# A change to a kernel

A Trainium2 kernel in raw Bass. Each change is traced through the code before it is run; then its result is given, and at the end why.

## The inputs

From the reference program:

~~~python
kernel_name = 'mk_gnn_preln_d4_gnn_r8_a6dd3f'
~~~

The reference program's inputs, by name, type and shape:

~~~text
x: float32 [6250, 64]
src: int32 [200000]
dst: int32 [200000]
edge_attr_16: float32 [200000, 16]
edge_attr_32: float32 [200000, 32]
L0_gnn_W_msg: float32 [2, 144, 128]
L0_gnn_b_msg: float32 [2, 128]
L0_gnn_W_ih: float32 [2, 192, 128]
L0_gnn_W_hh: float32 [2, 192, 64]
L0_gnn_b_ih: float32 [2, 192]
L0_gnn_b_hh: float32 [2, 192]
L1_gnn_W1: float32 [64, 128]
L1_gnn_b1: float32 [128]
L1_gnn_W2: float32 [128, 64]
L1_gnn_b2: float32 [64]
L2_gnn_W_l: float32 [64, 64]
L2_gnn_b_l: float32 [64]
L2_gnn_W_r: float32 [64, 64]
L2_gnn_W_e: float32 [16, 64]
L2_gnn_b_e: float32 [64]
L3_gnn_W1: float32 [64, 160]
L3_gnn_b1: float32 [64]
L3_gnn_W2: float32 [64, 64]
L3_gnn_b2: float32 [64]
L3_gnn_w_ih: float32 [192, 64]
L3_gnn_w_hh: float32 [192, 64]
L3_gnn_b_ih: float32 [192]
L3_gnn_b_hh: float32 [192]
~~~

## The kernel

This version passes the check below. Parts that the changes do not touch are left out, as marked.

~~~python
import concourse.bass as bass
from concourse import mybir
from contextlib import ExitStack
P = 128
N = 6250
E = 200000
H = 64
F16, F32 = 16, 32
NT = -(-N // P)
TB = 4
NB = -(-NT // TB)
NTP = NB * TB
# ... lines 13 to 48 left out
CHB = CH + 5
# ... lines 50 to 55 left out
HX = H + 2 + E16W
# ... lines 57 to 69 left out
def gnn(nc, D, out):
    with ExitStack() as ctx:
# ... lines 72 to 75 left out
        def sem(name):
            return ctx.enter_context(nc.semaphore(name))
# ... lines 78 to 87 left out
        amat = [a.bitcast(f8).rearrange("p (s d) -> p s d", d=P) for a in amat_w]
# ... lines 89 to 134 left out
        W = {k: sb("sb_" + k, list(a.shape)) for k, a in D.items() if k[0] == "w"}
        scr = sb("scr", [P, 3 * CHP])
        hsp = [a.bitcast(bf16).rearrange("p (t f) -> p t f", f=3 * H) for a in (scr[:, 0:NT * 3 * H // 2], hsp_odd)]
# ... lines 138 to 144 left out
        VR = 4
# ... lines 146 to 233 left out
        msg_h = msg_w.bitcast(bf16).rearrange("p (q n k f w) -> p q n k f w", q=DEEP, k=3, f=H, w=2)[:, :, :, :, :, 1]
        net_used = [0]
        def net_part():
            net_used[0] += DEEP * GC * P // 2
            assert net_used[0] <= TC
            return arena[:, net_used[0] - DEEP * GC * P // 2:net_used[0]]
        masks = net_part().bitcast(bf16).rearrange("p (q d j) -> p q d j", q=DEEP, j=GC)
        onehotT = net_part().bitcast(bf16).rearrange("p (q e) -> p q e", q=DEEP)
        dst_rows = net_part().bitcast(bf16).rearrange("p (q e) -> p q e", q=DEEP)
        e32t = net_part()[0:2 * F32, :].rearrange("p (q e) -> p q e", q=DEEP)
        drel = sb("drel", [P, 4, GC], i16)
        gath_w = late_part(GC * 3 * H // 2)
        gath = parts3(gath_w)
        qblk = gath_w[:, 0:TB * H].rearrange("p (n f) -> p n f", f=H)
        qsp = hsp[1]
        hstage = late_part3(TB, HX)
        hT = late_part(TB * P)[0:HX, :]
        uT_odd = aT
        hT_odd = late[0:HX, 0:TB * P]
        rz = late_part3(TB, 2 * H)
        rest0 = late_part3(TB, H)
        rest1 = late_part3(TB, H)
        ps_all = ps("ps_all", [P, 8, 512])
        ps_front = ps_all[:, 0:3, :]
        ps_back = ps_all[:, 3:6, :]
        ps_flat = ps_all[:, :, :].rearrange("p b c -> p (b c)")
        ps_sums = ps_flat[:, 0:NT * SLOT].rearrange("p (t c) -> p t c", c=SLOT)[:, :, 0:3 * E16W]
        ps_zz = ps_front[:, 0:2, :]
        ps_t = ps_front[:, 2, :]
        ps_a = ps_back[:, 0, :]
        ps_m = ps_back[:, 1, :]
        ps_acc = ps_back[:, 2, :]
        ps_z = [ps_zz[:, 0, :], ps_zz[:, 1, :]]
        ps_g_odd = ps_zz[:, :, :].rearrange("p b (c f) -> p (b c) f", f=256)
        ps_g = ps_all[:, 6:8, :].rearrange("p b (c f) -> p (b c) f", f=256)
        ps_d = ps_all[:, 6:8, :]
        ps_pq = ps_acc[:, :].rearrange("p (n f) -> p n f", f=2 * H)
        edge_z = [z[:, :, 0:2 * 3 * H].rearrange("p b (c k f) -> p b c k f", c=2, k=3) for z in (ps_front, ps_back)]
        bank_w = [ps_z[0], ps_z[1], ps_t, ps_a]
        bank_c = [ps_t, ps_a, ps_m]
        FIRST = 4 * 512
        bank_d = [ps_flat[:, FIRST + b * 512:FIRST + b * 512 + 3 * HW] for b in range(2)]
        table = nc.dram_tensor("table", (NT * P, 3 * H), bf16).ap()
        ptable = nc.dram_tensor("ptable", (NT * P, H), f32).ap()
        a_dram = nc.dram_tensor("a_dram", (NT, P, TC // 4), f32).ap()
        low_dram = nc.dram_tensor("low_dram", (CHP * P,), bf16).ap()
        dst_dram = nc.dram_tensor("dst_dram", (P, CHP // 2), f32).ap()
        itiles_dram = nc.dram_tensor("itiles_dram", (P, P * SC // 2), f32).ap()
        vis_dram = nc.dram_tensor("vis_dram", (1, VW * 6 + GL), f32).ap()
        sums_dram = nc.dram_tensor("sums_dram", (P, NT * HW), f32).ap()
        s_x = sem("s_x")
        s_load = sem("s_load")
        s_cst = sem("s_cst")
        s_cum = sem("s_cum")
        s_rel = sem("s_rel")
        s_mask = sem("s_mask")
        s_ones = sem("s_ones")
        s_cumd = sem("s_cumd")
        s_mm = sem("s_mm")
        s_dst = sem("s_dst")
        s_edge = sem("s_edge")
        s_zero = sem("s_zero")
        s_bnd = sem("s_bnd")
        s_bndf = sem("s_bndf")
        s_tab = sem("s_tab")
        s_wsem = sem("s_wsem")
        s_keys = sem("s_keys")
        s_woh = [sem(f"s_woh{i}") for i in range(GS)]
        s_win = sem("s_win")
        s_winf = [sem(f"s_winf{i}") for i in range(GF)]
        s_at = [sem("s_at0"), sem("s_at1")]
        s_ast = [sem("s_ast0"), sem("s_ast1")]
        s_atf = [sem("s_atf0"), sem("s_atf1")]
        s_build = sem("s_build")
        s_al = [sem(f"s_al{j}") for j in range(4)]
        s_alf = [sem(f"s_alf{j}") for j in range(4)]
        s_or = sem("s_or")
        s_d = sem("s_d")
        s_df = sem("s_df")
# ... lines 313 to 318 stand in the diff
        s_pool = sem("s_pool")
        s_sq = sem("s_sq")
        s_sqd = sem("s_sqd")
        s_oh = sem("s_oh")
        s_ohT = sem("s_ohT")
        s_seg = [sem(f"s_seg{b}") for b in range(TH)]
        s_e16 = sem("s_e16")
        s_e3 = sem("s_e3")
        s_e2 = sem("s_e2")
        s_st = sem("s_st")
        s_last = sem("s_last")
        s_lg = sem("s_lg")
        s_lgd = sem("s_lgd")
        s_hrdy = sem("s_hrdy")
        s_tw = sem("s_tw")
        s_twd = sem("s_twd")
        s_idx = sem("s_idx")
        s_g = [sem(f"s_g{j}") for j in range(GC)]
        s_gf = [sem(f"s_gf{b}") for b in range(TH)]
        s_acc = sem("s_acc")
        s_accf = sem("s_accf")
        s_et = [sem(f"s_et{q}") for q in range(DEEP)]
        s_db = [sem(f"s_db{q}") for q in range(DEEP)]
        s_sg = sem("s_sg")
        s_done = sem("s_done")
        s_vt = sem("s_vt")
        s_cols = sem("s_cols")
        s_ge = sem("s_ge")
        s_rows = sem("s_rows")
        s_dl = sem("s_dl")
        s_low = sem("s_low")
        s_lowd = sem("s_lowd")
        s_row = [sem(f"s_row{r}") for r in range(RING)]
        s_land = sem("s_land")
        s_free = sem("s_free")
        s_y = sem("s_y")
        s_z = sem("s_z")
        s_r1 = sem("s_r1")
        s_rl = sem("s_rl")
        s_aux = sem("s_aux")
        s_park = sem("s_park")
        s_side = sem("s_side")
        s_xl = sem("s_xl")
        s_dn = sem("s_dn")
        s_red = sem("s_red")
        s_dfr = sem("s_dfr")
        s_so = sem("s_so")
        s_sof = sem("s_sof")
        s_sl = sem("s_sl")
        s_wc = sem("s_wc")
        s_wcd = sem("s_wcd")
        s_stg = sem("s_stg")
        s_tp = sem("s_tp")
        s_stgf = sem("s_stgf")
        s_uT = sem("s_uT")
        s_hT = sem("s_hT")
        s_a = sem("s_a")
        s_aT = sem("s_aT")
        s_gt = sem("s_gt")
        s_gtf = sem("s_gtf")
        s_rz = sem("s_rz")
        s_rzf = sem("s_rzf")
        s_cd = sem("s_cd")
        s_cdd = sem("s_cdd")
        s_th = sem("s_th")
        s_hb = sem("s_hb")
        s_qf = sem("s_qf")
        s_hst = sem("s_hst")
        s_pq = sem("s_pq")
        s_pt = sem("s_pt")
        s_out = sem("s_out")
        def upper(a):
            return a.bitcast(bf16).rearrange("p n (f w) -> p n f w", w=2)[:, :, :, 1]
        def bc(ap2, n):
            return ap2.unsqueeze(2).broadcast_to([ap2.shape[0], ap2.shape[1], n])
        def first_chunk(eng, lo, g, size=GC, last=CH + GC - 1):
            return nc.s_assert_within(eng.snap(lo + g * size), 0, last, skip_runtime_bounds_check_because=
                                      "the last group starts at or below this chunk")
        def visits(eng, block, first, last):
            lim = [(0, PAD_C), (0, PAD_C), (0, NT - 1), (0, NT - 1), (1, NG), (0, PAD_C)]
            _, vals = nc.values_load_multi_w_load_instructions(
                visit_tab[0:1, ds(block, 1), first:last, :].rearrange("o b a w -> o (b a w)"), engines=[eng.engine],
# ... lines 401 to 411 left out
        def all_visits(eng, first, last, visit):
            for n, regs in enumerate(visits(eng, 0, first, last)):
                visit(n, n, *regs)
            with eng.Fori(1, NV // 4 - 1) as i:
                for m, regs in enumerate(visits(eng, i, first, last)):
                    visit(None, m, *regs)
            for n0 in (NV // 4 * 4 - 4, NV // 4 * 4):
                for m, regs in enumerate(visits(eng, n0 // 4, first, last)):
# ... lines 420 to 446 left out
        def _(sp):
# ... lines 448 to 491 left out
            with sp.Fori(1, NT // 2) as i:
# ... lines 493 to 503 left out
            def dense():
                with sp.Fori(0, NT // 4) as i:
# ... lines 506 to 515 left out
            def write_table(k):
                sp.dma_start(table.rearrange("(t p) f -> p t f", p=P), hsp[k % 2][:, :, :]).then_inc(s_tw, 16)
# ... lines 518 to 559 left out
            with sp.Fori(1, NG // RING) as i:
# ... lines 561 to 570 left out
        def _(pool):
            pool.memset(vcol_h[:, 0:1], 1.0)
            pool.iota(pcol_i[:, :], [[0, 1]], base=0, channel_multiplier=1)
            pool.iota(cidx_i, [[1, CHP]], base=1, channel_multiplier=0).then_inc(s_cst, 1)
            for s in (s_gtf, s_rzf, s_accf, s_df, s_dfr, s_sof, *s_gf, *s_seg, *s_woh, *s_winf, *s_atf, *s_alf, s_qf):
                pool.sem_inc(s, 1)
            for s in (s_df, s_dfr, s_sof):
                pool.sem_inc(s, 1)
            pool.memset(ident[:, :], 0.0).then_inc(s_pool, 1)
            pool.wait_ge(s_pool, 1)
            pool.sem_inc(s_pool, -1)
            pool.affine_select(out=ident[:, :], in_=ident[:, :], compare_op=ALU.not_equal, fill=1.0,
                               base=0, pattern=[[-1, P]], channel_multiplier=1)
            pool.memset(ident_h[:, :], 0.0).then_inc(s_pool, 1)
            pool.wait_ge(s_pool, 1)
            pool.sem_inc(s_pool, -1)
            pool.affine_select(out=ident_h[:, :], in_=ident_h[:, :], compare_op=ALU.not_equal, fill=1.0,
                               base=0, pattern=[[-1, P]], channel_multiplier=1)
            pool.memset(later[:, :], 0.0).then_inc(s_pool, 1)
            pool.wait_ge(s_pool, 1)
            pool.sem_inc(s_pool, -1)
            pool.affine_select(out=later[:, :], in_=later[:, :], compare_op=ALU.is_ge, fill=-1.0,
                               base=0, pattern=[[1, P]], channel_multiplier=-1)
            pool.memset(ones_sq[:, :], 1.0)
            pool.memset(zeros[:, :], 0.0)
            pool.memset(zrow_h[:, :], 0.0)
            pool.memset(ones_c[:, :], 1.0).then_inc(s_ones, 1)
            pool.memset(flag[:, :], 0)
            pool.memset(deg[:, :], 0.0).then_inc(s_zero, 1)
            pool.wait_ge(s_tab, 1)
            pool.sem_inc(s_tab, -1)
            pool.wait_ge(s_e16, 16)
            for n in range(NV):
                pool.wait_ge(s_e2, n + 1)
                pool.tensor_tensor(eparts[:, n % VR, 2, :, :], eparts[:, n % VR, 1, :, :], eparts_h[:, n % VR, 1, :, :],
                                   ALU.subtract).then_inc(s_e3, 1)
            pool.wait_ge(s_last, 1)
            pool.sem_inc(s_last, -1)
            for t in range(NT):
                pool.indirect_dma_start(last_rows[:, t, :], None, D["e16"],
                                        bass.IndirectOffsetOnAxis(ap=last_i[:, t:t + 1], axis=0)).then_inc(s_lg, 16)
            pool.wait_ge(s_lg, 16 * NT)
            pool.sem_inc(s_lgd, 1)
            def spread():
                pool.wait_ge(s_twd, 1)
                pool.sem_inc(s_twd, -1)
                with pool.Fori(0, NT) as t:
                    lo, ng = load_range(pool, t)
                    with pool.Fori(0, ng) as g:
                        c = first_chunk(pool, lo, g)
                        for b in range(TH):
                            pool.wait_ge(s_gf[b], 1)
                            pool.sem_inc(s_gf[b], -1)
                            pool.tensor_copy(idx_st[:, 2 * b:2 * b + 2], src_i[:, ds(c + 2 * b, 2)]).then_inc(s_idx, 1)
                            pool.wait_ge(s_idx, 1)
                            pool.sem_inc(s_idx, -1)
                            for j in (2 * b, 2 * b + 1):
                                pool.indirect_dma_start(
                                    gath[:, j, :], None, table,
                                    bass.IndirectOffsetOnAxis(ap=idx_st[:, j:j + 1], axis=0)).then_inc(s_g[j], 16)
            pool.wait_ge(s_flag, 1)
            pool.sem_inc(s_flag, -1)
            big = pool.value_load(flag[0:1, 0:1], min_val=0, max_val=1)
            def after(ins):
                ins.then_inc(s_pool, 1)
                pool.wait_ge(s_pool, 1)
                pool.sem_inc(s_pool, -1)
            def split_block(parts, n):
                pool.wait_ge(s_hb, 1)
                pool.sem_inc(s_hb, -1)
                r0, r1 = rest0[:, 0:n, :], rest1[:, 0:n, :]
                after(pool.tensor_copy(r0, qblk[:, 0:n, :]))
                pool.sem_inc(s_qf, 1)
                after(pool.tensor_copy(parts[:, :, 0:H], r0))
                after(pool.tensor_tensor(r1, r0, parts[:, :, 0:H], ALU.subtract))
                after(pool.tensor_copy(parts[:, :, H:2 * H], r1))
                after(pool.tensor_tensor(r0, r1, parts[:, :, H:2 * H], ALU.subtract))
                after(pool.tensor_copy(parts[:, :, 2 * H:3 * H], r0))
            def split_blocks(k):
# ... lines 650 to 655 stand in the diff
                if k < 4:
                    pool.sem_inc(s_hrdy, 1)
            pool.wait_ge(s_side, 80)
            for k in range(5):
                with pool.If(big):
                    spread()
                split_blocks(k)
            pool.wait_ge(s_twd, 1)
            pool.sem_inc(s_twd, -1)
            pool.sem_inc(s_free, RING)
            for g in range(NG):
                pool.wait_ge(s_free, 1)
                pool.sem_inc(s_free, -1)
                for j in range(GC):
                    pool.indirect_dma_start(
                        grow[:, g % RING, j, :], None, ptable,
                        bass.IndirectOffsetOnAxis(ap=src_i[:, g * GC + j:g * GC + j + 1], axis=0)).then_inc(s_row[g % RING], 16)
        @block.scalar
        def _(act):
            def norm():
                act.wait_ge(s_sq, 1)
                act.sem_inc(s_sq, -1)
                act.activation(norm_sq, norm_c, ACT.Square).then_inc(s_sqd, 1)
                act.wait_ge(s_sq, 1)
                act.sem_inc(s_sq, -1)
                act.activation(rstd[:, :], rstd[:, :], ACT.Sqrt).then_inc(s_sqd, 1)
            def copy_uT(to=uT):
                act.wait_ge(s_tp, 1)
                act.sem_inc(s_tp, -1)
                act.sem_inc(s_stgf, 1)
                act.copy(to[:, :], ps_t[:, :]).then_inc(s_uT, 1)
            def copy_hT(to=hT):
                act.copy(to[:, :], ps_m[0:HX, :]).then_inc(s_hT, 1)
            def sigmoid(g):
                act.wait_ge(s_gt, 1)
                act.sem_inc(s_gt, -1)
                act.wait_ge(s_rzf, 1)
                act.sem_inc(s_rzf, -1)
                act.activation(rz[:, :, :], g[:, :, H:3 * H], ACT.Sigmoid).then_inc(s_rz, 1)
            def gates(g):
                sigmoid(g)
                tanh()
            def tanh():
                act.wait_ge(s_cd, 1)
                act.sem_inc(s_cd, -1)
                act.activation(cand[:, :, :], cand[:, :, :], ACT.Tanh).then_inc(s_th, 1)
            def gru():
                act.preload_act_table(ACT.Sigmoid)
                def turned(b):
                    copy_uT((uT, uT_odd)[b % 2])
                    copy_hT((hT, hT_odd)[b % 2])
                turned(0)
                turned(1)
                for b in range(NB):
                    sigmoid((ps_g, ps_g_odd)[b % 2])
                    if b + 2 < NB:
                        turned(b + 2)
                    tanh()
            def split(parts, rows, rest, scale=1.0):
                for i in range(len(SPLIT)):
                    t0, t1 = SPLIT[i]
                    if i == 0:
                        act.wait_ge(s_sp1, 1)
                        act.sem_inc(s_sp1, -1)
                    act.activation(parts[:, t0:t1, 0:H], rows[:, t0:t1, :], ACT.Copy, scale=scale).then_inc(s_sp2, 1)
                for p in (1, 2):
                    for t0, t1 in SPLIT:
                        act.wait_ge(s_sp1, 1)
                        act.sem_inc(s_sp1, -1)
                        act.activation(parts[:, t0:t1, p * HW:p * HW + H], rest[:, t0:t1, :],
                                       ACT.Copy).then_inc(s_sp2, 1)
            act.preload_act_table(ACT.Copy)
            act.wait_ge(s_tab, 1)
            act.sem_inc(s_tab, -1)
            act.wait_ge(s_e16, 16)
            def features(n, c, t):
                if n >= VR:
                    act.wait_ge(s_st, n - VR + 1)
# ... lines 734 to 754 left out
            def tile_keys(before, b):
                lo, n = load_range(act, before, (6, 7))
                with act.Fori(0, n) as g:
# ... lines 758 to 761 left out
            def build_tile(b):
# ... lines 763 to 766 left out
                for w in range(WT):
# ... lines 768 to 770 left out
                    act.activation(amat[b][:, :, w * DW:(w + 1) * DW],
# ... lines 772 to 779 left out
            with act.Fori(0, NT // 2) as i:
# ... lines 781 to 790 left out
            for b in range(NB):
# ... lines 792 to 808 left out
            with act.Fori(1, NB):
# ... lines 810 to 816 left out
            with act.Fori(0, NB):
# ... lines 818 to 820 left out
            with act.Fori(0, NB):
# ... lines 822 to 832 left out
            with act.Fori(1, NB):
# ... lines 834 to 851 left out
        def _(pe):
            def zero_acc(stop):
                return pe.matmul(ps_acc[:, 0:3 * H], zrow_h[0:1, 0:P], zrow_h[0:1, 0:3 * H], start=not stop, stop=stop)
            def spread(k):
                total = pe.value_load(tile_tab[0:1, NT:NT + 1, 2], min_val=0, max_val=NT * GMAX)
                first = pe.snap(total * k * big)
                with pe.Fori(0, NT) as t:
                    (ng,) = load_range(pe, t, (1,))
                    before = pe.value_load(tile_tab[0:1, ds(t, 1), 2:3].rearrange("o w a -> o (w a)"), min_val=0, max_val=NT * GMAX)
                    pe.wait_ge(s_accf, 1)
                    pe.sem_inc(s_accf, -1)
                    zero_acc(False)
                    def add(g):
                        landed = pe.snap((first + before + g + 1) * 16)
                        for b in range(TH):
                            pe.wait_ge(s_oh, 1)
                            pe.sem_inc(s_oh, -1)
                            for j in (2 * b, 2 * b + 1):
                                pe.wait_ge(s_g[j], landed)
                                m = pe.matmul(ps_acc[:, 0:3 * H], onehot[:, j, :], gath[:, j, :], start=False, stop=False)
                            m.then_inc(s_seg[b], 1)
                            pe.drain().then_inc(s_gf[b], 1)
                    with pe.Fori(0, ng) as g:
                        add(g)
                    zero_acc(True).then_inc(s_acc, 1)
            def edge_net():
                def new(t, m):
                    z = (ps_front, ps_back)[m % 2]
                    pe.wait_ge(s_ohT, 1)
                    pe.sem_inc(s_ohT, -1)
                    for j in range(GC):
                        pe.matmul(z[:, j // 2, j % 2 * 3 * H:(j % 2 + 1) * 3 * H], onehotT[:, m, j * P:(j + 1) * P],
                                  qsp[:, ds(t, 1), :], start=j % 2 == 0, stop=False)
                    for b in range(TH):
                        last = pe.matmul(edge_z[m % 2][:, b, :, 0, :], e32t[:, m, b * P:(b + 1) * P],
                                         W["w_e3"][:, :].rearrange("p (c f) -> p c f", f=H), start=False, stop=True)
                    last.then_inc(s_z, 1)
                def seg(m):
                    pe.wait_ge(s_rl, 1)
                    pe.sem_inc(s_rl, -1)
                    for j in range(GC):
                        last = pe.matmul(ps_d[:, m % 2, 0:3 * H], masks[:, m, :, j], msg_h[:, m, j, :, :],
                                         start=j == 0, stop=j == GC - 1)
                    last.then_inc(s_sg, 1)
                def visit(n, m, t):
                    if n is None or n + 2 < NV:
                        new(t, (m + 2) % DEEP)
                    seg(m)
                new(0, 0)
                pe.wait_ge(s_side, 80)
                t1 = pe.value_load(visit_tab[0:1, 0:1, 2, 3:4].rearrange("o b w -> o (b w)"), min_val=0, max_val=NT - 1)
                new(t1, 1)
                all_visits(pe, 3, 4, visit)
            def front(u, hh):
                pe.wait_ge(s_stg, 1)
                pe.sem_inc(s_stg, -1)
                if u:
                    for j in range(TB):
                        last = pe.transpose(ps_t[:, j * P:(j + 1) * P], stage[:, j, :], ident[:, :])
                if hh:
                    for j in range(TB):
                        last = pe.transpose(ps_m[0:HX, j * P:(j + 1) * P], hstage[:, j, :], ident[:, :])
                last.then_inc(s_tp, 1)
            def turned():
                pe.wait_ge(s_uT, 1)
                pe.sem_inc(s_uT, -1)
                pe.wait_ge(s_hT, 1)
                pe.sem_inc(s_hT, -1)
            def gate_products(k, odd=False):
                g, u, hh = (ps_g_odd, uT_odd, hT_odd) if odd else (ps_g, uT, hT)
                for j in range(TB):
                    col = slice(j * P, (j + 1) * P)
                    pe.matmul(g[:, j, :], hh[:, col], W[f"w_h{k}"][:, :], start=True, stop=False)
                    last = pe.matmul(g[:, j, 0:3 * H], u[:, col], W[f"w_i{k}"][:, :], start=False, stop=True)
                last.then_inc(s_gt, 1)
            def gru(k):
                front(True, True)
                turned()
                front(True, True)
                for b in range(NB):
                    if b == NB - 1:
                        pe.wait_ge(s_cdd, 1)
                        pe.sem_inc(s_cdd, -1)
                    gate_products(k, b % 2 == 1)
                    if b + 1 < NB:
# ... lines 937 to 956 stand in the diff
                for j in range(TB):
                    last = pe.transpose(ps_m[0:HX, j * P:(j + 1) * P], hstage[:, j, :], ident[:, :])
                last.then_inc(s_tp, 1)
            def late_products():
                pe.wait_ge(s_hT, 1)
                pe.sem_inc(s_hT, -1)
                pe.wait_ge(s_accf, 1)
                pe.sem_inc(s_accf, -1)
                for j in range(TB):
                    last = pe.matmul(ps_pq[:, j, :], hT[0:H + 2, j * P:(j + 1) * P], W["w_pq"][:, :], start=True, stop=True)
                last.then_inc(s_pq, 1)
            def layer(k, first=None, second=None, hh=None, pq=False):
                def turn():
                    front(True, hh is not None)
                def product(b):
                    pe.wait_ge(s_uT, 1)
                    pe.sem_inc(s_uT, -1)
                    first(b).then_inc(s_a, 1)
                def gates():
                    if hh is None:
                        pe.wait_ge(s_aT, 1)
                        pe.sem_inc(s_aT, -1)
                    else:
                        turned()
                    pe.wait_ge(s_gtf, 1)
                    pe.sem_inc(s_gtf, -1)
                    if hh is None:
                        for j in range(TB):
                            last = second(j, slice(j * P, (j + 1) * P))
                        last.then_inc(s_gt, 1)
                    else:
                        gate_products(hh)
                def block(b, late, tiles=(None, None, None)):
                    if tiles[0] is not None:
                        tile(k, tiles[0])
                    turn()
                    if tiles[1] is not None:
                        tile(k, tiles[1])
                    if hh is not None:
                        gates()
                    else:
                        product(b)
                    if late:
                        late_rows()
                    if tiles[2] is not None:
                        tile(k, tiles[2])
                    if late:
# ... lines 1004 to 1019 stand in the diff
                    with pe.Fori(2 if pq else 1, NB - 1) as b:
                        block(b - 1, pq, (0, 1, 2))
                        tile(k, 3)
                    tile(k, 0)
                    block(NB - 2, pq)
                    block(NB - 1, pq)
                if pq:
                    late_rows()
                    late_products()
            def first_dense(b):
                pe.wait_ge(s_dn, 1)
                pe.sem_inc(s_dn, -1)
                pe.wait_ge(s_df, 1)
                pe.sem_inc(s_df, -1)
                for i in range(NT):
                    last = pe.matmul(bank_d[b], amat[b][:, i, :], hsp_first[:, i, :], start=i == 0, stop=i == NT - 1)
                last.then_inc(s_d, 1)
            def build_tile(t, before, dense=False):
                if True:
                    for k in range(WT):
                        if k == 1 and before is not None:
                            first_dense(before)
                        if k == 0:
                            mores = load_runs(pe, more_tab[0:1, ds(t, 1), 0, :].rearrange("o t w -> o (t w)"),
                                              (GWMAX - 1,))
                        i, rest, more = k % GF, GF + k % 2, mores[k]
                        pe.wait_ge(s_winf[i], 1)
                        pe.sem_inc(s_winf[i], -1)
                        def product(u, j, **flags):
                            return pe.matmul(bank_w[i][:, 0:WC], oh_lo[u][:, j, :], oh_hi[u][:, j, :],
                                             **{"start": False, "stop": False, **flags})
                        pe.wait_ge(s_wsem, 1)
                        pe.sem_inc(s_wsem, -1)
                        product(i, 0, start=True)
                        for j in range(1, GW - 1):
                            product(i, j)
                        with pe.If(more):
                            with pe.Fori(0, more):
                                for u in (GF, GF + 1) if dense else (rest,):
                                    pe.wait_ge(s_wsem, 1)
                                    pe.sem_inc(s_wsem, -1)
                                    for j in range(GW):
                                        m = product(u, j)
                                    m.then_inc(s_woh[u], 1)
                        product(i, GW - 1, stop=True).then_inc(s_win, 1)
            pe.wait_ge(s_cst, 1)
            for k in range(13):
                pe.wait_ge(s_bnd, k + 1)
                for a in range(2):
                    for half in range(2):
                        m = pe.matmul(bank_w[2 * a + half][0:1, 0:NW // 2], vcol_h[:, 0:1],
                                      bounds[k % 8 * 2 + a][:, half * (NW // 2):(half + 1) * (NW // 2)],
                                      start=k == 0, stop=k == 12)
                m.then_inc(s_bndf, 1)
            pe.wait_ge(s_ones, 1)
            pe.sem_inc(s_ones, -1)
            pe.wait_ge(s_vt, 1)
            pe.sem_inc(s_vt, -1)
            for k in range(3):
                m = pe.matmul(ps_acc[:, k:k + 1], rowg[:, k, 0:P].rearrange("o p -> o p"), ones_c[0:1, 0:1], start=True, stop=True)
            m.then_inc(s_cols, 1)
            pe.wait_ge(s_ge, 1)
            pe.sem_inc(s_ge, -1)
            pe.matmul(ps_d[0:1, 0, 0:VW], vcol_h[:, 0:1], ge_visit, start=True, stop=True)
            pe.matmul(ps_d[0:1, 1, 0:VW], vcol_h[:, 1:2], ge_visit, start=True, stop=True)
            pe.matmul(ps_m[0:1, 0:GL], vcol_h[:, 1:2], ge_here[:, 0:GL], start=True, stop=True).then_inc(s_rows, 1)
            pe.wait_ge(s_tab, 1)
            pe.sem_inc(s_tab, -1)
            pe.wait_ge(s_e16, 16)
            def zero_sums(stop):
                for b in range(-(-NT * SLOT // 512)):
                    last = pe.matmul(ps_all[:, b, :], zrow_h[0:1, 0:P],
                                     zrow_h[0:1, 0:SLOT].unsqueeze(1).broadcast_to([1, 512 // SLOT, SLOT]),
                                     start=not stop, stop=stop)
                return last
            zero_sums(False)
            def feature_sums(n, t):
                to = ps_flat[:, ds(t * SLOT, 3 * E16W)].rearrange("p (k f) -> p k f", k=3)
                pe.wait_ge(s_mask, n + 1)
                pe.wait_ge(s_e3, n + 1)
                for j in range(SC):
                    last = pe.matmul(to, otile[:, n % VR, :, j], eparts_h[:, n % VR, :, j, :],
                                     start=False, stop=False)
                last.then_inc(s_st, 1)
            for n in range(NV):
                if n % 4 == 0:
                    tiles = visit_tiles(pe, n // 4)
                feature_sums(n, tiles[n % 4])
            zero_sums(True).then_inc(s_st, 1)
            pe.wait_ge(s_cum, 1)
            pe.sem_inc(s_cum, -1)
            pe.matmul(ps_acc[:, 0:NTP], later[:, :], deg[:, :], start=True, stop=False)
            pe.matmul(ps_acc[:, 0:NTP], ones_sq[:, :], rstd[:, :], start=False, stop=True).then_inc(s_cumd, 1)
            pe.wait_ge(s_load, 16 * n_load)
            for k in range(3):
                pe.matmul(bank_c[k][0:HX, 0:256], ident[0:HX, 0:HX], W[f"w_h{k}"][:, :], start=True, stop=False)
                pe.matmul(bank_c[k][0:HX, 0:3 * H], W[f"w_x{k}"][:, :], W[f"w_i{k}"][:, :], start=False, stop=True)
                pe.matmul(bank_c[k][:, 256:256 + 3 * H], W[f"w_a{k}"][:, :], W[f"w_i{k}"][:, :], start=True,
                          stop=True).then_inc(s_wc, 1)
            pe.wait_ge(s_wcd, 3)
            pe.sem_inc(s_wcd, -3)
            pe.wait_ge(s_build, 1)
            pe.sem_inc(s_build, -1)
            build_tile(0, None, True)
            build_tile(1, 0, True)
            with pe.Fori(1, DENSE // 2) as i:
                build_tile(i * 2, 1, True)
                build_tile(i * 2 + 1, 0, True)
            with pe.Fori(DENSE // 2, NT // 2) as i:
                build_tile(i * 2, 1)
                build_tile(i * 2 + 1, 0)
            build_tile(NT - 1, 1)
            first_dense(0)
            pe.wait_ge(s_or, 1)
            pe.sem_inc(s_or, -1)
            pe.matmul(ps_m[0:1, 0:1], ones_c[:, :], lohi[:, 7:8], start=True, stop=True).then_inc(s_flag1, 1)
            pe.wait_ge(s_flag, 1)
            pe.sem_inc(s_flag, -1)
            big = pe.value_load(flag[0:1, 0:1], min_val=0, max_val=1)
            with pe.If(big):
                spread(0)
            gru(0)
            pe.wait_ge(s_aux, 1)
            pe.sem_inc(s_aux, -1)
            for b in range(NB):
                if b >= 2:
                    pe.wait_ge(s_hT, 1)
                    pe.sem_inc(s_hT, -1)
                for j in range(TB):
                    last = pe.transpose((ps_m, ps_acc)[b % 2][0:H, j * P:(j + 1) * P], aux[:, b * TB + j, :], ident[:, :])
                last.then_inc(s_tp, 1)
            pe.wait_ge(s_hT, 2)
            pe.sem_inc(s_hT, -2)
# ... lines 1153 to 1161 stand in the diff
            def mean(b):
# ... lines 1163 to 1170 stand in the diff
        def _(v):
            def link(ins):
                ins.then_inc(s_v, 1)
                v.wait_ge(s_v, 1)
                v.sem_inc(s_v, -1)
            def block_of(buf, b):
                return buf[:, ds(b * TB, TB), :]
            def norm():
                link(v.reduce_sum(mu[:, :], norm_x, AX))
                link(v.tensor_scalar(mu[:, :], mu[:, :], 1.0 / H, None, ALU.mult))
                v.tensor_tensor(norm_c, norm_x, bc(mu[:, :], H), ALU.subtract).then_inc(s_sq, 1)
                v.wait_ge(s_sqd, 1)
                v.sem_inc(s_sqd, -1)
                link(v.reduce_sum(rstd[:, :], norm_sq, AX))
                link(v.tensor_scalar(rstd[:, :], rstd[:, :], 1.0 / H, EPS, ALU.mult, ALU.add))
                v.reciprocal(rstd[:, :], rstd[:, :]).then_inc(s_sq, 1)
                v.wait_ge(s_sqd, 1)
                v.sem_inc(s_sqd, -1)
                link(v.scalar_tensor_tensor(out=h[:, :, :], in0=norm_c, scalar=0.0,
                                            in1=bc(rstd[:, :], H), op0=ALU.max, op1=ALU.mult))
            def norm_block(b):
                xb = block_of(x, b)
                link(v.reduce_sum(mu4[:, :], xb, AX))
                link(v.tensor_scalar(mu4[:, :], mu4[:, :], 1.0 / H, None, ALU.mult))
                link(v.tensor_tensor(cand[:, :, :], xb, bc(mu4[:, :], H), ALU.subtract))
                link(v.tensor_tensor(dif[:, :, :], cand[:, :, :], cand[:, :, :], ALU.mult))
                link(v.reduce_sum(rstd4[:, :], dif[:, :, :], AX))
                link(v.tensor_scalar(rstd4[:, :], rstd4[:, :], 1.0 / H, EPS, ALU.mult, ALU.add))
                v.reciprocal(rstd4[:, :], rstd4[:, :]).then_inc(s_sq, 1)
                v.wait_ge(s_sqd, 1)
                v.sem_inc(s_sqd, -1)
                link(v.scalar_tensor_tensor(out=block_of(h, b), in0=cand[:, :, :], scalar=0.0,
                                            in1=bc(rstd4[:, :], H), op0=ALU.max, op1=ALU.mult))
            def make_onehots(c, b):
                v.wait_ge(s_seg[b], 1)
                v.sem_inc(s_seg[b], -1)
                v.tensor_tensor(onehot[:, 2 * b:2 * b + 2, :], bc(dst_s[:, ds(c + 2 * b, 2)], P),
                                itile[:, :].unsqueeze(1).broadcast_to([P, 2, P]), ALU.is_equal).then_inc(s_oh, 1)
            def tile_sum(t):
                v.wait_ge(s_acc, 1)
                v.sem_inc(s_acc, -1)
                link(v.tensor_reduce(pair[:, ds(t, 1), 0:H],
                                     ps_acc[:, 0:3 * H].rearrange("p (k f) -> p f k", k=3), AX, ALU.add))
                v.sem_inc(s_accf, 1)
            def spread():
                with v.Fori(0, NT) as t:
                    lo, ng = load_range(v, t)
                    link(v.tensor_scalar(itile[:, :], iota_h[:, 0:P], tbase[:, ds(t, 1)], None, ALU.subtract))
                    with v.Fori(0, ng) as g:
                        c = first_chunk(v, lo, g)
                        for b in range(TH):
                            make_onehots(c, b)
                    tile_sum(t)
                link(v.tensor_scalar(pair[:, 0:NT, 0:H], pair[:, 0:NT, 0:H], 1.0 / SCALE, None, ALU.mult))
            def edge_net():
                def mask(m, n2):
                    return v.tensor_tensor(masks[:, m, :, :], drel[:, n2, :].unsqueeze(1).broadcast_to([P, P, GC]),
                                           itiles[:, :, :], ALU.is_equal)
                def relative(c, t, n2):
                    return v.tensor_scalar(drel[:, n2, :], dst_s[:, ds(c, GC)], tbase[:, ds(t, 1)], None, ALU.add)
                def turned(m):
                    v.wait_ge(s_db[m], 16)
                    v.sem_inc(s_db[m], -16)
                    v.wait_ge(s_et[m], 16)
                    v.sem_inc(s_et[m], -16)
                    v.tensor_scalar(onehotT[:, m, :], dst_rows[:, m, :], pcol[:, 0:1], None, ALU.is_equal).then_inc(s_ohT, 1)
                def summed(m):
                    v.wait_ge(s_sg, 1)
                    v.sem_inc(s_sg, -1)
                    return v.tensor_reduce(red[:, m % 2, :], ps_d[:, m % 2, 0:3 * H].rearrange("p (k f) -> p f k", k=3),
                                           AX, ALU.add)
                def total(t, m):
                    sums = pair[:, ds(t, 1), 0:H].rearrange("p t f -> p (t f)")
                    return v.tensor_tensor(sums, sums, red[:, m % 2, :], ALU.add)
                def visit(n, m, c2, before, t2, g1):
                    def has(k):
                        return n is None or 0 <= n + k < NV
                    q = nc.s_assert_within(v.snap((g1 + (RING - 1)) % RING), 0, RING - 1,
# ... lines 1249 to 1322 left out
            def gru(k):
# ... lines 1324 to 1341 left out
                def block(b):
# ... lines 1343 to 1347 left out
                    if b + 3 < NB:
# ... lines 1349 to 1352 left out
                    if b == NB - 3:
# ... lines 1354 to 1369 left out
                for b in range(NB):
# ... lines 1371 to 1373 left out
            def layer(staged, update, early=None, phases=True, pq=None):
# ... lines 1375 to 1378 left out
                def red(j):
                    v.wait_ge(s_d, 1)
                    v.sem_inc(s_d, -1)
                    v.sem_inc(s_alf[j], 1)
                    link(v.tensor_reduce(stage[:, j, 0:H], ps_z[j % 2][:, 0:3 * H].rearrange("p (k f) -> p f k", k=3),
# ... lines 1384 to 1398 left out
                with v.If(big):
# ... lines 1400 to 1402 left out
                    with v.Fori(1, NB) as b:
# ... lines 1404 to 1413 left out
                    update(NB - 1)
                    if pq:
                        v.sem_inc(s_pt, 1)
                with v.Else():
# ... lines 1418 to 1420 left out
                    if pq:
                        step(1, False)
                        with v.Fori(2, PT_B + 2) as b:
                            step(b, True)
                        v.sem_inc(s_pt, 1)
                        with v.Fori(PT_B + 2, NB - 1) as b:
                            step(b, True)
                    else:
                        with v.Fori(1, NB - 1) as b:
# ... lines 1430 to 1433 left out
                    if pq:
                        pq(NB - 3)
                    if early:
                        early()
                    staged(NB - 1)
                    update(NB - 2)
                    if pq:
                        pq(NB - 2)
                    if early:
                        early()
                    update(NB - 1)
                stage_free()
                if pq:
                    pq(NB - 1)
# ... lines 1448 to 1490 left out
            def last_sums(t):
                v.wait_ge(s_d, 1)
                v.sem_inc(s_d, -1)
                link(sums_of(first_sums[:, t, :], bank_d[t % 2]))
                v.sem_inc(s_df, 1)
            def build_tile(t, sums, dense=False):
                if sums:
# ... lines 1498 to 1500 left out
                    v.wait_ge(s_d, 1)
                    v.sem_inc(s_d, -1)
# ... lines 1503 to 1509 left out
                for k in range(WT):
# ... lines 1511 to 1526 left out
                    with v.If(more):
                        with v.Fori(0, more) as g:
# ... lines 1529 to 1594 left out
            here, last, ahead = rowg[:, 1, 0:P], rowg[:, 3, 1:], rowg[:, 3, 0:P]
# ... lines 1596 to 1599 left out
            sixths(last, rowf[:, 3, :])
            link(v.tensor_tensor(last, last, here, ALU.max))
            v.tensor_tensor(rowg[:, 2, 0:P], ahead, here, ALU.subtract)
            link(v.tensor_tensor(rowf[:, 2, :], last, here, ALU.subtract))
# ... lines 1604 to 1677 left out
            for k in range(NTQ):
                last = v.scalar_tensor_tensor(out=src_words[:, :, k], in0=srch[:, 0:CHB], scalar=float(k), in1=src_byte,
                                              op0=ALU.is_equal, op1=ALU.mult)
            link(last)
# ... lines 1682 to 1686 left out
            with v.Fori(0, 2) as t:
                build_tile(t, False, True)
            with v.Fori(2, DENSE) as t:
                build_tile(t, True, True)
            with v.Fori(DENSE, NT) as t:
# ... lines 1692 to 1782 left out
    I = {k: np.asarray(a) for k, a in inputs.items()}
# ... lines 1784 to 1836 left out
~~~

## The check

Each version is built for the chip and then run in the instruction-level simulator with its race detector on. The run must end, and the outputs must be finite and agree with the reference within bounds. A version can fail by a data race, a semaphore race, a deadlock, NaN or inf, wrong values, a read of memory that it has not written, or a refusal by the build. The simulator fills memory that was never written with NaN and refuses most reads of bytes that still belong to an earlier tile.

## Change 1, to the kernel above

~~~diff
--- before.py
+++ after.py
@@ -313,6 +313,7 @@
         s_sp1 = sem("s_sp1")
         s_sp2 = sem("s_sp2")
         s_hsp = sem("s_hsp")
+        s_most = sem("s_most")
         s_flag1 = sem("s_flag1")
         s_flag = sem("s_flag")
         s_v = sem("s_v")
@@ -650,6 +651,7 @@
                 to = hsp[(k + 1) % 2]
                 with pool.Fori(0, NB - 1) as b:
                     split_block(to[:, ds(b * TB, TB), :], TB)
+                pool.sem_inc(s_most, 1)
                 t = (NB - 1) * TB
                 split_block(to[:, t:NT, :], NT - t)
                 pool.sem_inc(s_hsp, 1)
@@ -937,20 +939,41 @@
                         turned()
                     if b + 2 < NB:
                         front(True, True)
-            def tile(k, b):
+            MOST = (NB - 1) * TB
+            def products(k, b, i0, i1):
+                for i in range(i0, i1):
+                    last = pe.matmul(ps_z[b % 2][:, 0:3 * H], amat[b][:, i, :], hsp[k % 2][:, i, :],
+                                     start=(i == 0), stop=(i == NT - 1))
+                return last
+            def tile_ready(b):
                 pe.wait_ge(s_al[b], 16)
                 pe.sem_inc(s_al[b], -16)
                 pe.wait_ge(s_df, 1)
                 pe.sem_inc(s_df, -1)
-                for i in range(NT):
-                    last = pe.matmul(ps_z[b % 2][:, 0:3 * H], amat[b][:, i, :], hsp[k % 2][:, i, :],
-                                     start=(i == 0), stop=(i == NT - 1))
-                last.then_inc(s_d, 1)
+            def tile(k, b):
+                tile_ready(b)
+                products(k, b, 0, NT).then_inc(s_d, 1)
+            def all_rows():
+                pe.wait_ge(s_hsp, 1)
+                pe.sem_inc(s_hsp, -1)
+            def first_tiles(k):
+                for b in range(2):
+                    tile_ready(b)
+                    products(k, b, 0, MOST)
+                all_rows()
+                for b in range(2):
+                    products(k, b, MOST, NT).then_inc(s_d, 1)
+                for b in range(2, TB):
+                    tile(k, b)
             def dense(k):
-                with pe.Fori(0, NT // 4):
+                first_tiles(k)
+                with pe.Fori(1, NT // 4):
                     for b in range(4):
                         tile(k, b)
                 tile(k, 0)
+            def most_rows():
+                pe.wait_ge(s_most, 1)
+                pe.sem_inc(s_most, -1)
             def late_rows():
                 pe.wait_ge(s_hst, 1)
                 pe.sem_inc(s_hst, -1)
@@ -1004,16 +1027,15 @@
                         late_products()
                     if hh is None:
                         gates()
-                pe.wait_ge(s_hsp, 1)
-                pe.sem_inc(s_hsp, -1)
+                most_rows()
                 with pe.If(big):
+                    all_rows()
                     spread(k)
                     block(0, False)
                     with pe.Fori(1, NB) as b:
                         block(b, pq)
                 with pe.Else():
-                    for j in range(TB):
-                        tile(k, j)
+                    first_tiles(k)
                     if pq:
                         block(0, False, (0, 1, 2))
                         tile(k, 3)
@@ -1153,9 +1175,9 @@
             layer(1, hh=1)
             layer(2, lambda b: pe.matmul(ps_a[:, :], W["w_c1"][:, :], uT[:, :], start=True, stop=True),
                   lambda j, col: pe.matmul(ps_g[:, j, 0:H], aT[:, col], W["w_c2"][:, :], start=True, stop=True))
-            pe.wait_ge(s_hsp, 1)
-            pe.sem_inc(s_hsp, -1)
+            most_rows()
             with pe.If(big):
+                all_rows()
                 spread(3)
             with pe.Else():
                 dense(3)
@@ -1163,8 +1185,8 @@
                 pe.matmul(ps_a[:, :], W["w_l"][:, :], uT[:, :], start=True, stop=False)
                 return pe.matmul(ps_a[:, :], W["w_le"][:, :], auxT[:, ds(b * (TB * P), TB * P)], start=False, stop=True)
             layer(4, mean, lambda j, col: pe.transpose(ps_g[:, j, 0:H], aT[0:H, col], ident[0:H, 0:H]), pq=True)
-            pe.wait_ge(s_hsp, 1)
-            pe.sem_inc(s_hsp, -1)
+            most_rows()
+            all_rows()
             edge_net()
             gru(2)
         @block.vector
~~~

### Trace

1. The hunks in order.
 - Hunk 1 adds semaphore `s_most`.
 - Hunk 2: Pool raises `s_most` after the loop over the first NB-1 blocks of `split_blocks`. `s_hsp` still comes after the last block.
 - Hunk 3 splits `tile` into `tile_ready` (`s_al[b]`, `s_df`) and `products` (`ps_z[b % 2]`, `amat[b]`, `hsp[k % 2]`). It adds `all_rows`, `first_tiles` and `most_rows`, and `dense` now starts with `first_tiles`.
 - Hunk 4: `layer` waits on `s_most`. The big branch then waits on `s_hsp`, and the else branch calls `first_tiles(k)`.
 - Hunk 5 does the same around `spread(3)` / `dense(3)`.
 - Hunk 6 waits on both semaphores before `edge_net()`.

2. Sizes. NT = ceil(6250/128) = 49, NB = ceil(49/4) = 13, MOST = 12*4 = 48. Pool's `Fori(0, NB - 1)` has trips 0..11, covering rows 0..47. The tail block has `t = 48` and covers row 48 alone. `products(k, b, 0, 48)` reads rows 0..47, and `products(k, b, 48, 49)` reads row 48. The boundary is the same on both engines.

3. Is `s_most` raised after the writes have landed? The last action of each `split_block` is `after(pool.tensor_copy(parts[:, :, 2 * H:3 * H], r0))`. `after` attaches `s_pool` to the copy and waits for it. The bare `pool.sem_inc(s_most, 1)` follows that wait, so it does not depend on sequencer dispatch order. The two earlier writes, to `0:H` and `H:2 * H`, go through `after` as well. All three column parts of rows 0..47 are complete.

4. Does PE read bytes that Pool is still writing? For layer k PE reads `hsp[k % 2]`. Pool in `split_blocks(k-1)` has `to = hsp[k % 2]`, the same buffer, and may be on row 48. In `p (t f)` layout rows occupy separate byte ranges of 192 bf16, so rows 0..47 and row 48 are disjoint. Row 48 is read only after `all_rows()`, and `s_hsp` is raised after the tail block's last `after`. The other buffer, `hsp[(k + 1) % 2]`, is written only by `split_blocks(k)`, which needs `s_hb` from the new layer's blocks.

5. Counts. Pool runs k = 0..4, giving five `s_most` and five `s_hsp`. PE consumes one pair in each of layer(1), layer(2), the block with `dense(3)`, layer(4), and before `edge_net()`: five pairs. Within an `If`, the big branch calls `all_rows` once, and the else branch calls it once inside `first_tiles`. Can `s_most` for the next k arrive before PE has lowered the present one? The next split needs `s_hb` of blocks built from this layer's products, which follow the wait. In the final pair both semaphores are lowered before the edge work. No wait can be met by a foreign increment.

6. Tile counts. `dense`: `first_tiles` gives 4 tiles, `Fori(1, 12)` gives 11*4 = 44, and `tile(k, 0)` gives 1, for 49 in all. In `layer`, `first_tiles` stands for the removed loop over four tiles. `s_d` increments: tiles 0 and 1 at their row-48 products, then tiles 2 and 3, still one per tile and in order. Vector's `red(j)` waits for one at a time and reads `ps_z[j % 2]`. Matmuls complete in program order by the Trainium skill's TensorE page, so `s_d` = 1 means bank 0 is complete.

7. Accumulation. Tile 0 opens bank 0 with `start=(i == 0)`. Tile 1 opens bank 1 while bank 0 is unfinished. The PSUM page says `first_mm` clears only the 2 KiB bank it addresses. `ps_z[0]` and `ps_z[1]` are banks 0 and 1 of `ps_all`, so bank 0 keeps its bits. The i = 48 products carry start False and stop True, and add correctly. Sum order per bank is still i = 0..48, so values do not change.

8. Can `tile_ready(1)` hang, now that tile 0 has not raised `s_d`? It needs a second `s_df` credit. Pool raises `s_df` once in the long list and once more in `for s in (s_df, s_dfr, s_sof)`, making 2. `first_dense` takes one and `last_sums` returns one. The returning line after `red` is left out, but `red` of every earlier tile precedes `update(NB - 2)` in program order, so both credits should be back. `s_al[1]` is fed by SP loads gated on `s_alf[1]`, which `red` raises for earlier tiles; the SP loop is left out. Before the change PE needed both credits too, with only bank 0's reduction able to help. If credit 2 came solely from tile 0's reduction, the initial two increments would not add up.

9. Can the wait for row 48 form a cycle? Pool's tail needs `s_hb` for block 12, and that block's PE work is issued before `most_rows()`. PE withholds nothing that the old wait on `s_hsp` supplied. Pool raises `s_hrdy` itself, without PE.

10. Are banks 0 and 1 free at the earlier time? The risky user is `ps_g_odd = ps_zz`, the same two banks, used by gru for odd b. In `gru(0)` the last odd block is 11 and block 12 is even, on `ps_g` (banks 6, 7). `s_most` comes after Pool has split block 11, which waits for `s_hb` of block 11. That block's h needs its sigmoid and candidate, both read from `ps_g_odd`, so those reads end before `s_hb`. With NB = 13 the parity closes it. Vector's gru body is left out, but the data chain forces this order.

11. Other tails. After layer(1) and layer(2) the final blocks use `ps_g` (banks 6, 7), `ps_t` (2), `ps_a` (3) and `ps_m` (4). Tile 48 used bank 0, and its `red` precedes `update(NB - 2)`; `s_df` guards it as well. The aux transposes use `ps_m` and `ps_acc`. `dense(3)` leaves only tile sums in banks 0 and 1, again under `s_df`. No access from Activation or Vector to these banks remains concurrent with PE.

12. The big branch takes `most_rows` then `all_rows` before `spread`, equal to the old order. Operands are unchanged bf16 and fp8 slices, and only one semaphore is added.

13. Weighing. No fault was found. The riskiest new access is the early PE write to banks 0 and 1 after `gru(0)`, closed by `pool.wait_ge(s_hb, 1)` for block 11 before `pool.sem_inc(s_most, 1)`. The remaining doubt lies in left-out Vector and SP lines. The forecast is that the version passes.

Verdict before the run: it passes the check (chance of passing: 88 in 100).

### Result

The version failed with a data race.

~~~text
PsumBankConflict: PSUM bank conflict (core 0): PE WRITE(ps_all) and the earlier DVE READ(ps_all) both use PSUM bank 0, partitions 0-31, and nothing orders them: the earlier instruction is DVE instruction #3652 and engine PE is only synchronized with DVE instructions through #3651.
Prior Instruction I-41019 : DVE TensorReduce out=[dt.float32@arena_set+25312:[[26775, 128], [1, 64]]] in=[dt.float32@ps_all_set:[[4096, 128], [1, 64], [64, 3]]] op=AluOpType.add axis=AxisListType.X  update:S[s_v]++1
Current Instruction I-27165 :  PE Matmult out=[dt.float32@ps_all_set:[[4096, 128], [1, 192]]] in=[dt.bfloat16@scr_set:[[9984, 128], [1, 192]], dt.float8e4@arena_set:[[107100, 128], [1, 128]]] start_tensor_calc=True stop_tensor_calc=False tile_size=(128, 128) tile_position=(0, 0) 
~~~

## Trying a fix

The message's write is PE's: start True on bank 0, moving operand row 0 of `scr`, so tile 0 of `first_tiles(k)` with even k, in `layer(2)` or `layer(4)`. The read is DVE #3652, a bank 0 sum; PE is ordered only after #3651. NT = 49 is odd: old tile 47 used bank 1, tile 48 bank 0, new tile 0 bank 0. With two `s_df` credits, tile 0's `pe.wait_ge(s_df, 1)` is met once tile 47 is reduced. The old `s_hsp` wait covered tile 48 through block 12; `most_rows()` stops at block 11. Step 11's `s_df` guard fails; likely `dense(3)` is the predecessor. The repair must order tile 0 after tile 48's sum. Requiring both credits inside `first_tiles` covers all its callers and keeps the early start.

~~~diff
--- before.py
+++ after.py
@@ -958,4 +958,5 @@
                 pe.sem_inc(s_hsp, -1)
             def first_tiles(k):
+                pe.wait_ge(s_df, 2)
                 for b in range(2):
                     tile_ready(b)
~~~

Both credits are home only after every earlier tile's reduction, so tile 0 follows tile 48's read. No deadlock is added: PE already takes two credits in `tile_ready(0)` and `tile_ready(1)` before it raises any `s_d`. The lowering is unchanged, and later returns need an `s_d` issued after the wait. The remaining doubt is the left-out place where Vector raises `s_df`, and a later fault hidden by this stop. Passing is likely. Chance of passing: 86 in 100.

The patched version passed the check.

The pass confirms that the conflict goes once tile 0 waits for both credits; it does not show which caller met it, and the patched version was not run on a chip. The patch cures the fault and keeps the early rows and the split at row 48. At the seam after `dense(3)` it gives up no safe overlap: tile 0 shares bank 0 with tile 48, and without the patch `tile_ready(1)` already had to wait for the credit of tile 48's reduction. The choice of `dense(3)` as predecessor rested on left-out lines, and the line with which Vector returns the credit after `red` is left out too.

## Why change 1 failed

The deciding rule comes from the code: a credit in a counting semaphore names no bank. As long as the new phase has taken no credit, only the full count of `s_df` shows that the last reduction is over. Layer 2 is shielded by the `s_stg` wait of layer 1's last block; `dense(3)` has no such block, so k = 4 is very likely. By the Trainium skill's PSUM page a chip would raise `PSUM_COLLISION` and could read wrong sums if the accesses overlapped (not run).

The trace in hindsight. Step 11 went wrong: "`dense(3)` leaves only tile sums in banks 0 and 1, again under `s_df`". It took a counting semaphore for protection of a particular bank. The conclusion "No access from Activation or Vector to these banks remains concurrent with PE" falls with it. The same step's "`s_df` guards it as well", about tile 48 of a layer, makes the same mistake: there the `s_stg` wait of the last block is the guard. Step 8 counted credits and asked only about a hang, without asking which tile's reduction returns the credit that `tile_ready(0)` takes. Its "both credits should be back" does not hold at the failing seam, where tile 48's reduction is not ordered before tile 0. Its "Before the change PE needed both credits too" is false as well: the old tile 0 raised `s_d` before tile 1 waited, so one credit could have served both.

Step 6 already had 4 + 44 + 1 = 49, and step 2 had row 48 outside `s_most`. Writing the banks beside the count gives 1, 0 at the end of `dense(3)` and 0, 1 at the start of `first_tiles(4)`. The patched version's full count removes the question of whose credit came back.

Steps 10 and 13 took the gru handover for the riskiest place; the handover without a `block` call, from `dense(3)` to `layer(4, ...)`, was the one to follow.

To carry over. When a wait is weakened between two phases that share banks through a counting semaphore, write out the bank sequence across the seam: with an odd number of tiles over two banks, the next credit may belong to the other bank.
